# A change to a kernel

A Trainium2 kernel in raw Bass. Each change is traced through the code before it is run; then its result is given, and at the end why.

## The inputs

From the reference program:

~~~python
kernel_name = 'mk_hybrid_d2_jaxref_r8_bd36d2'
~~~

The reference program's inputs, by name, type and shape:

~~~text
L0_attn_a_hidden_states: float32 [16, 256, 128]
L0_attn_a_Wq: float32 [1024, 128]
L0_attn_a_bq: float32 [1024]
L0_attn_a_Wk: float32 [1024, 128]
L0_attn_a_bk: float32 [1024]
L0_attn_a_Wv: float32 [1024, 128]
L0_attn_a_bv: float32 [1024]
L0_attn_a_Wo: float32 [128, 1024]
L0_attn_a_bo: float32 [128]
L0_attn_b_w_qkv: float32 [128, 384]
L0_attn_b_w_out: float32 [128, 128]
L0_ffn_w_gate: int32 [384, 128]
L0_ffn_w_up: int32 [384, 128]
L0_ffn_w_down: int32 [128, 384]
L1_attn_a_w_attn: float32 [384, 128]
L1_attn_a_w_proj: float32 [128, 128]
L1_attn_b_Wq: float32 [128, 128]
L1_attn_b_bq: float32 [128]
L1_attn_b_Wk: float32 [128, 128]
L1_attn_b_bk: float32 [128]
L1_attn_b_Wv: float32 [128, 128]
L1_attn_b_bv: float32 [128]
L1_attn_b_Wo: float32 [128, 128]
L1_attn_b_bo: float32 [128]
L1_attn_b_U: float32 [8, 8]
L1_attn_b_V: float32 [8, 8]
L1_ffn_w_gate: float32 [352, 128]
L1_ffn_w_up: float32 [352, 128]
L1_ffn_w_down: float32 [128, 352]
~~~

## The kernel

This version passes the check below. Parts that the changes do not touch are left out, as marked.

~~~python
from contextlib import ExitStack
import concourse.bass as bass
import numpy as np
from concourse import mybir
F32 = mybir.dt.float32
F32R = mybir.dt.float32r
BF16 = mybir.dt.bfloat16
I32 = mybir.dt.int32
ACT = mybir.ActivationFunctionType
ALU = mybir.AluOpType
AX = mybir.AxisListType
P = 128
SEQS, TOK, DIM = 16, 256, 128
TILES = TOK // P
BATCH = SEQS
RING = 2
FIRST = 2
HEADS = 16
BIG_D = 64
BIG = HEADS * BIG_D
CHUNKS = BIG // P
# ... lines 22 to 32 left out
EPS = 1e-5
# ... lines 34 to 36 left out
GROUPS = 4
AHEAD = {"band": None, "causal": "ffn0", "chunk": "ffn0", "lowrank": "ffn1", "end": "ffn1"}
# ... lines 39 to 41 left out
UNITS = [(kind, b) for kind in (*ATTENTIONS, "end") for b in range(BATCH)]
SCORE_FILLS = {"band": 6, "causal": 6, "chunk": 2, "lowrank": 8}
EXP_FILLS = {"band": 2, "causal": 2, "chunk": 1, "lowrank": 2}
EXP_GROUPS = {"band": 4, "causal": 4, "chunk": 2, "lowrank": 4}
# ... lines 46 to 49 left out
def norm_steps(ahead):
    quantised = [("xq", i) for i in range(len(XQ_OPS))] if ahead == "ffn1" else []
    return [("xn", bool(ahead)), *quantised, ("xT", bool(ahead)), ("low", bool(ahead))]
def forward_steps(kind):
# ... lines 54 to 66 stand in the diff
            if j >= CAST_LAG:
                steps.append(("cast", j - CAST_LAG))
        return steps + [("v", 0), ("v", 1)]
    return steps + [("qk", 0), ("rope",), ("cast", 0), ("cast", 1), ("stack",), ("v", 0)]
def maxima_steps(kind):
    return [("score", i) for i in range(SCORE_FILLS[kind])] + [("parts",)] * (kind != "end")
def back_steps(kind):
    steps = [("nm",)]
    for g in range(EXP_GROUPS[kind] + 1):
        if g < EXP_GROUPS[kind]:
            steps += [("S", g, f) for f in range(EXP_FILLS[kind])]
        if g:
            steps.append(("V", g - 1))
# ... lines 80 to 94 stand in the diff
        "xT": [("pe", 0.22)],
        "low": [("act", 0.28), ("dve", 0.34)],
        "ffn": [("pe", 0.65), ("act", 0.91)] if i == 3 else [("pe", 0.97), ("act", 0.36)] if fp4
        else [("pe", 0.95), ("act", 0.49)] if i == 1 else [("pe", 0.48), ("act", 0.28)],
# ... lines 99 to 105 stand in the diff
        "qk": [("pe", 0.72), ("act", 0.85)] if big else [("pe", 0.72 if low else 1.43)],
        "rope": [("dve", 0.8)] if low else [("dve", 1.3), ("pool", 1.25)],
        "cast": [("act", 0.52)] if big else [("act", 0.52), ("pool", 1.1)],
# ... lines 109 to 112 left out
        "stack": [("sp", 7.6)],
        "v": [("pe", 1.4), ("act", 0.92)] if big else [("pe", 0.67), ("act", 0.28)],
        "score": [("pe", {"band": 0.78, "causal": 0.56 if i > 1 else 0.77, "chunk": 0.3, "lowrank": 0.24}.get(kind)), ("dve", 1.13)],
        "parts": [("pool", 1.0)],
        "nm": [("pe", 0.12), ("act", 0.28)],
        "S": [("pe", {"band": 0.99 if narrow else 1.74, "causal": 0.55 if narrow else 0.8, "chunk": 0.52, "lowrank": 0.48}.get(kind)),
              ("act", 0.49 if narrow else 0.92)],
        "V": [("pe", {"band": 2.24, "causal": 0.79, "chunk": 0.61, "lowrank": 1.13}.get(kind))]
        + ([("act", 0.77 if i == GROUPS - 1 else 0.49)] if big else [("act", 0.92)] * (step == LAST_V.get(kind))),
        "den": [("pe", 0.22), ("dve", 1.22)],
        "rden": [("pe", 0.12), ("act", 0.28)],
# ... lines 124 to 130 stand in the diff
    same = u and AHEAD[UNITS[u - 1][0]] == AHEAD[kind]
    if eng == "pe":
        if name == "fp4t":
            yield u, ("fp4q", step[1]), "dve"
        if name == "xT":
            yield u, ("xq", 1) if step[1] and AHEAD[kind] == "ffn1" else ("xn", step[1]), "pool"
# ... lines 137 to 140 left out
        if name == "down":
# ... lines 142 to 170 left out
    if eng == "dve":
# ... lines 172 to 189 left out
        if name == "sum" and step[1] >= 2:
            yield u, ("sum", step[1] - 2), "pool"
        elif name == "sum" and u:
            yield u - 1, ("sum", CHUNKS - 2 + step[1]), "pool"
        if name == "rope":
            yield u, ("qk", 0), "pe"
            if u > BATCH:
                yield u - 1, ("cast", 1), "pool"
        if step == ("score", 0) and u >= 2:
            yield u - 2, ("parts",), "pool"
        if name == "out" and kind in CONSTANT:
            yield u, ("bias",), "pool"
    if eng == "act":
        if kind == "band" and name == "qk" and step[1] >= 2:
            yield u, ("cos", step[1] - 2), "pool"
        elif kind == "band" and name == "qk" and u:
            yield u - 1, ("cos", CHUNKS - 2 + step[1]), "pool"
        if name == "low":
            yield u, ("xT", step[1]), "pe"
        if name == "cast" and kind == "band":
            yield u, ("sum", step[1]), "pool"
            if step[1] == 0 and u:
                yield u - 1, ("score", SCORE_FILLS["band"] - 1), "pe"
        elif step == ("cast", 0):
            yield u, ("rope",), "dve" if kind == "lowrank" else "pool"
            if u > BATCH:
                yield u - 1, ("stack",), "sp"
        elif step == ("cast", 1):
            yield u, ("cast", 0), "pool"
        if name == "v" and u == BATCH:
            yield u, ("clear",), "pool"
        elif name == "v" and u >= RING:
            yield u - RING, LAST_V[UNITS[u - RING][0]], "pe"
        if name == "S" and step[1] >= 2:
            yield u, ("V", step[1] - 2), "pe"
        elif name == "S" and u:
# ... lines 226 to 232 stand in the diff
                yield (u - 1, ("xq", 0), "dve") if step[1] and same and AHEAD[kind] == "ffn1" else (u - 1, ("xT", step[1]), "pe")
        if name == "parts":
# ... lines 235 to 253 left out
    if eng == "sp" and name == "stack":
        yield u, ("cast", 1), "pool"
        if u == BATCH:
            yield u, ("zero",), "pool"
        if u >= BATCH + RING:
# ... lines 259 to 261 left out
BACK_FILLS = ("nm", "S", "den", "rden", "scale", "ctx", "ctxT", "out")
FRONT_FILLS = ("xT", "ffn", "down", "qk", "v", "score", "fp4t")
ENGINES = ("pe", "act", "dve", "pool", "sp")
STAGES = ("tail", "finish", "forward", "operands", "maxima", "back")
SETTLE = {"pe": 0.18, "act": 0.12, "dve": 0.1, "pool": 0.08, "sp": 4.0}
WAKE = {"pe": 0.05, "act": 0.03, "dve": 0.03, "pool": 0.07, "sp": 0.1}
# ... lines 268 to 303 stand in the diff
        return kind != "band"
    if name == "qk":
        return kind in ("band", "lowrank")
    if name == "ffn":
        return step[1] == 2 and AHEAD[kind] == "ffn0"
    return name in ("xT", "down", "nm", "den", "rden", "ctx", "ctxT", "out")
def released_by(u, step):
    name, small = step[0], UNITS[u][0] != "band"
    if name in ("xT", "down"):
        return u, ({"xT": "low", "down": "res"}[name], *step[1:]), "dve"
# ... lines 314 to 320 left out
def queued():
    stages = {stage: [] for stage in STAGES}
    for u, (kind, _) in enumerate(UNITS):
        if kind != "band":
            stages["forward"] += [(u, step) for step in forward_steps(kind)]
            stages["finish"] += [(u, step) for step in finish_steps(kind)]
# ... lines 327 to 335 left out
    for stage, steps in stages.items():
        for u, step in steps:
            before_this = None
            for eng, time in work(UNITS[u][0], step):
                waits = [*needs(u, step, eng)] + [before_this] * (before_this is not None)
                queues[stage, eng].append((u, step, time, waits))
                before_this = (u, step, eng)
    earlier = {(u, step, eng): waits + [(*q[i - 1][:2], eng)] * (i > 0)
               for (_, eng), q in queues.items() for i, (u, step, _, waits) in enumerate(q)}
# ... lines 345 to 358 left out
def make_plan():
# ... lines 360 to 365 left out
    while left:
# ... lines 367 to 370 left out
        for eng in ENGINES:
            best = None
            for stage in STAGES:
                key = stage, eng
                if heads[key] == len(queues[key]):
                    continue
                u, step, time, waits = queues[key][heads[key]]
                if key not in ready:
                    if any(w not in done for w in waits):
                        continue
                    ready[key] = max((done[w] for w in waits), default=0.0) + WAKE[eng]
# ... lines 382 to 392 left out
        _, start, key = pick
        (stage, eng), (u, step, time, _) = key, queues[key][heads[key]]
# ... lines 395 to 410 left out
        free[eng] = start + time
        done[u, step, eng] = start + time + SETTLE[eng]
        order[eng].append(("back" if stage in ("back", "tail") else "front", u, step))
    return order, slots, max(free.values())
ORDER, SLOT, MODEL_END = make_plan()
def numbered(eng, half, wanted):
    keys = [(u, step) for h, u, step in ORDER[eng] if h == half and wanted(u, step)]
    return {key: i for i, key in enumerate(keys)}
def stats_numbered(eng):
# ... lines 420 to 432 stand in the diff
    ctx = ExitStack()
    with ctx:
        def sb(name, shape, dt=F32):
            return ctx.enter_context(nc.sbuf_tensor(name, shape, dt))
        def ps(name, shape):
            return ctx.enter_context(nc.psum_tensor(name, shape, F32))
        loop_sems = []
        def sem(name, kept=False):
            s = ctx.enter_context(nc.semaphore(name))
            if not kept:
                loop_sems.append(s)
            return s
# ... lines 445 to 452 left out
        eps = sb("eps", [P, TILES])
        rope = {"band": sb("rope_band", [P, 2, TOK]), "causal": sb("rope_causal", [P, 2, TOK]),
                "chunk": sb("rope_chunk", [P, 2, TOK])}
# ... lines 456 to 458 left out
        band_o = sb("band_o", [P, CHUNKS, DIM])
        small_qkv = {n: [sb(f"{n}_qkv{i}", [P, 5, P], F32R) for i in range(2)] for n in SMALL}
        small_o = {n: sb(f"{n}_o", [P, DIM]) for n in SMALL}
        low_bias = sb("low_bias", [P, 3])
        const_row = [sb(f"const_row{i}", [1, DIM]) for i in range(2)]
        const = {n: sb(f"const_{n}", [P, DIM]) for n in CONSTANT}
        int_gu = sb("int_gu", [P, H0C, 2, P], F32R)
        int_d = sb("int_d", [P, H0C, DIM])
# ... lines 467 to 474 stand in the diff
        xn_attn = sb("xn", [P, TILES, DIM])
# ... lines 476 to 496 left out
        rden = sb("rden", [P, TILES, HEADS])
        den_sb = sb("den_sb", [P, TOK])
        small_d = sb("small_d", [P, 2, TOK])
        ctxT = sb("ctxT", [P, CHUNKS, TOK])
# ... lines 501 to 529 left out
        scratch = nc.dram_tensor("scratch", [2, TERMS, P, TOK], BF16, kind="Internal").ap()
        x0_loaded = sem("x0_loaded", kept=True)
# ... lines 532 to 538 stand in the diff
        front_full = sem("front_full")
        back_full = sem("back_full")
# ... lines 541 to 571 left out
        dve_link = sem("dve_link")
# ... lines 573 to 578 left out
        def quantise(v, link, buffers, dst, src, n, keep, which, pieces=1):
# ... lines 580 to 633 left out
        def loaded(eng, *names):
            for n in names:
                eng.wait_ge(loads[a["loads"].index(n)], 16)
        def load_tokens(sp, b, landed):
            sp.dma_start(x[:, b], a["x"][b].rearrange("(t p) c -> p t c", p=P)).then_inc(landed, 16)
        with nc.Block() as block:
            @block.sync
            def _(sp):
                for n in a["loads"]:
                    if n in targets:
                        sp.dma_start(targets[n], a[n]).then_inc(loads[a["loads"].index(n)], 16)
# ... lines 645 to 651 left out
            def _(pool):
# ... lines 653 to 666 left out
            def _(act):
                loaded(act, "band_qk_a")
                nc.scalar.activation(qk_half(0, 0), st_qk[0], ACT.Copy).then_inc(set_high, 1)
                loaded(act, "band_v")
                nc.scalar.activation(band_v[0][:], st_v, ACT.Copy).then_inc(set_high, 1)
                loaded(act, "band_qk_b")
                nc.scalar.activation(qk_half(0, 1), st_qk[1], ACT.Copy).then_inc(set_high, 1)
                loaded(act, "small")
                for i, n in enumerate(("causal", "chunk")):
                    nc.scalar.activation(small_qkv[n][0][:], st_small[:, i], ACT.Copy).then_inc(set_high, 1)
# ... lines 677 to 679 left out
            def _(dve):
                linked = [0]
                def link(ins):
                    linked[0] += 1
                    ins.then_inc(dve_link, 1)
                    dve.wait_ge(dve_link, linked[0])
# ... lines 686 to 703 left out
                link(nc.vector.tensor_copy(small_o["lowrank"][:], slots[:, 0, 512:512 + P]))
# ... lines 705 to 707 left out
                for i in range(2):
                    nc.vector.tensor_tensor(const_row[i][:], slots[0:1, 1, 512 * i:512 * i + P], st_bo[:, i], ALU.add).then_inc(set_dve, 1)
# ... lines 710 to 713 left out
            def _(pe):
# ... lines 715 to 752 left out
        def released(eng, u, step):
            eng.wait_ge(slot_free[SLOT[u, step][1]], SLOT[u, step][2] + 1)
# ... lines 755 to 765 left out
        with nc.Block() as block:
            @block.sync
            def _(sp):
                def front_half(u, step):
                    kind, b = UNITS[u]
                    if kind == "end" and step == ("res",):
                        sp.wait_ge(x_final, b + 1)
                        sp.dma_start(out[b].rearrange("(t p) c -> p t c", p=P), x[:, b]).then_inc(stored, 16)
# ... lines 774 to 776 left out
                    sp.wait_ge(split_done, s + 1)
                    if s:
                        sp.wait_ge(stack_loaded, 64 * s)
# ... lines 780 to 782 left out
                    for t, n in ((0, 3), (3, 2), (5, 1)):
                        sp.dma_start(scratch[1, t:t + n].rearrange("t p n -> p t n"),
                                     parts[:, 0:n, 1, :]).then_inc(scratch_written, 16)
                    sp.wait_ge(scratch_written, WRITES * (s + 1))
                    sp.wait_ge(back_full, last_exp(max(u - RING, BATCH - RING) if s < RING else u - RING) + 1)
                    sp.wait_ge(stack_zeroed, 1)
                    for qk in range(2):
                        rows = scratch[qk].rearrange("t (d h) n -> (t d) h n", h=HEADS)
                        for half in range(2):
                            sp.dma_start(stack[qk][64 * half:64 * half + KROWS, b % RING],
                                         rows[:, half::2, :]).then_inc(stack_loaded, 16)
                walk("sp", front_half, None)
# ... lines 795 to 804 stand in the diff
                    linked[0] += 1
                    ins.then_inc(pool_link, 1)
                    pool.wait_ge(pool_link, linked[0])
                def norm(u, ahead):
                    b = UNITS[u][1]
                    xn = xn_ffn if ahead else xn_attn
                    if ahead and u == BATCH:
                        pool.wait_ge(pv_done, gbase[BATCH - RING + 1])
                    elif ahead and qbase[u]:
                        pool.wait_ge(xq_scaled, qbase[u])
                    elif u > BATCH * ahead:
# ... lines 816 to 823 stand in the diff
                    last = SCORE_FILLS[UNITS[u][0]] - 1
                    for i in range(max(0, last - SLOTS + 1), last + 1):
# ... lines 826 to 830 left out
                    link(nc.gpsimd.tensor_copy(p1, twice(src)))
                    link(nc.gpsimd.tensor_tensor(rest, src, p1[:, :, 0, :], ALU.subtract))
                    link(nc.gpsimd.tensor_copy(p2, twice(rest)))
                    nc.gpsimd.tensor_tensor(p3, twice(rest), p2, ALU.subtract).then_inc(nm_ready, 1)
                def clear_values():
                    pool.wait_ge(pv_done, gbase[BATCH])
                    link(nc.gpsimd.memset(small_va, 0.0))
                    nc.gpsimd.memset(small_va[:, :, :, :, SD:SD + 1].rearrange("p b t h d -> p (b t h) d"), 1.0).then_inc(values_clear, 1)
# ... lines 839 to 844 stand in the diff
                    if step == ("parts",):
                        negated_maxima(u)
                    if step == ("rope",) and kind != "lowrank":
                        pool.wait_ge(rope_ready, 2 * (sbase[u] + 1))
                        nc.gpsimd.tensor_tensor(small_r, small_r, small_d[:], ALU.add).then_inc(rot_ready, 1)
                    if step == ("bias",):
                        pool.wait_ge(xn_ready, 2 * (XN_NO[u, False] + 1))
                        nc.gpsimd.tensor_tensor(x[:, b], x[:, b], const[kind][:].unsqueeze(1).to_broadcast([P, TILES, DIM]),
                                                ALU.add).then_inc(const_added, 1)
                    if step == ("clear",):
                        clear_values()
                    if step == ("zero",):
                        pool.wait_ge(back_full, last_exp(BATCH - RING) + 1)
# ... lines 858 to 870 left out
                    if step[0] == "cos":
# ... lines 872 to 876 left out
                        nc.gpsimd.tensor_tensor(rope_part[:, c % 2, 0], biased[:, c % 2], rope["band"][:, 0:1, :].to_broadcast([P, 2, TOK]),
                                                ALU.mult).then_inc(cosine_ready, 1)
                    if step[0] == "sum":
# ... lines 880 to 886 left out
                        nc.gpsimd.tensor_tensor(band_r[:, b % RING, j], part[:, 0], part[:, 1], ALU.add).then_inc(band_sum, 1)
                    if kind in SMALL and step == ("cast", 0):
# ... lines 889 to 891 left out
                        nc.gpsimd.tensor_tensor(small_d[:], small_r, parts[:, 0], ALU.subtract).then_inc(rest1, 1)
                    if kind in SMALL and step == ("cast", 1):
                        s = sbase[u]
                        pool.wait_ge(cast2, s + 1)
# ... lines 896 to 907 stand in the diff
                    copy((xT_ffn if ahead else xT_attn)[0][:], slot(u, ("xT", ahead))[:, 0:TOK]).then_inc(xh_ready, 1)
                def ffn(u, i):
                    kind = AHEAD[UNITS[u][0]]
                    n, F = FRONT_NO[u, ("ffn", i)], slot(u, ("ffn", i))
                    if i < 3:
                        act.wait_ge(front_full, n + 1)
                        if kind == "ffn0":
# ... lines 915 to 917 left out
                            nc.scalar.activation(dst, gate, ACT.Tanh, scale=0.5 / 127.0).then_inc(th_ready, 1)
                        else:
                            nc.scalar.activation(th[i - 1][:, 0:HID1], F[:, 0:HID1], ACT.Tanh, scale=0.5).then_inc(th_ready, 1)
# ... lines 921 to 927 left out
                             F[0:H1C[2], :, 2 * P:3 * P]).then_inc(free_sem(u, ("ffn", i)), 1)
# ... lines 929 to 934 stand in the diff
                        high_part(u, step[1])
                    if kind == "band" and name == "qk":
# ... lines 937 to 941 left out
                        for qk in range(2):
                            nc.scalar.activation(biased[:, c % 2, qk], slot(u, step)[:, TOK * qk:TOK * (qk + 1)], ACT.Identity,
                                                 bias=bias_qk[:, j, qk:qk + 1]).then_inc(biased_ready, 1)
# ... lines 945 to 966 left out
                    if kind in SMALL and name == "v":
                        n = FRONT_NO[u, step]
                        act.wait_ge(front_full, n + 1)
                        if u == BATCH:
# ... lines 971 to 974 left out
                             slot(u, step)[:, 0:TOK].rearrange("p (t h d) -> p t h d", t=TILES, d=SD)).then_inc(free_sem(u, step), 1)
# ... lines 976 to 981 stand in the diff
                        copy((nmT if name == "nm" else rdT)[:], slot(u, step).bitcast(BF16)[:, 0:TOK]).then_inc(free_sem(u, step), 1)
                    if name == "S":
# ... lines 984 to 988 left out
                        nc.scalar.activation(probs[:, g % 2, step[2], :, 0:width],
                                             slot(u, step).rearrange("p (a n) -> p a n", a=2)[:, :, 0:width],
                                             ACT.Exp, scale=(BIG_D if kind == "band" else SD) ** -0.5).then_inc(free_sem(u, step), 1)
                    if name == "V":
# ... lines 993 to 996 left out
                        if kind == "band":
                            copy(ctxT[:, 2 * g:2 * g + 2, :], ctx_ps[:, 0, :].rearrange("p (c n) -> p c n", c=2)).then_inc(ctx_free, 1)
# ... lines 999 to 1003 left out
                        else:
                            copy(ctxT[:, 0:4, :].rearrange("p (a g) n -> p a (g n)", a=2), ctx_ps[:]).then_inc(ctx_free, 1)
                    if name == "ctxT":
                        n = BACK_NO[u, step]
                        act.wait_ge(back_full, n + 1)
                        copy(ctxT[:, 4, :], slot(u, step)[:, 0:TOK]).then_inc(free_sem(u, step), 1)
                walk("act", front_half, back_half)
            @block.vector
            def _(dve):
                linked = [0]
                def link(ins):
# ... lines 1015 to 1027 stand in the diff
                        dve.wait_ge(xq_ready, qbase[u])
                    quantise(nc.vector, link, tokens_q, None, xn_ffn.rearrange("p t c -> p (t c)"), TILES * DIM, 1.0, XQ_OPS[0])
                    dve.sem_inc(xq_scaled, 1)
                def low_part(u, ahead):
                    hi, lo = xT_ffn if ahead else xT_attn
                    dve.wait_ge(xh_ready, LOW_NO[u, ahead] + 1)
                    nc.vector.tensor_tensor(lo[:], slot(u, ("xT", ahead))[:, 0:TOK], hi[:], ALU.subtract).then_inc(free_sem(u, ("xT", ahead)), 1)
                def ffn(u, i):
# ... lines 1036 to 1040 left out
                    elif u == BATCH:
                        dve.wait_ge(band_sum, BATCH * CHUNKS)
                    else:
                        released(dve, u - 1, ("ffn", 2))
                        if AHEAD[UNITS[u - 1][0]] == "ffn0":
                            dve.wait_ge(front_full, FRONT_NO[u - 1, ("down",)] + 1)
# ... lines 1047 to 1056 left out
                    nc.vector.tensor_tensor(h_out, g_out, up, ALU.mult).then_inc(free_sem(u, ("ffn", i)), 1)
                def quantise_hidden(u, i):
# ... lines 1059 to 1063 left out
                    quantise(nc.vector, link, hidden_q, None, h1.rearrange("p t c -> p (t c)"), TILES * HID1, 0.5, QUANT_OPS[i])
                    if i == 1:
                        dve.sem_inc(hq_scaled, 1)
                def down(u):
                    n, b = FRONT_NO[u, ("down",)], UNITS[u][1]
                    dve.wait_ge(front_full, n + 1)
                    xb = x[:, b].rearrange("p t c -> p (t c)")
                    scale = 0.5 / 127.0 ** 3 if AHEAD[UNITS[u][0]] == "ffn0" else 0.5
                    nc.vector.scalar_tensor_tensor(xb, slot(u, ("down",))[:, 0:TOK], scale, xb, ALU.mult, ALU.add).then_inc(free_sem(u, ("down",)), 1)
                    released(dve, u, ("down",))
# ... lines 1074 to 1080 stand in the diff
                    t, h, heads, width = score_part(UNITS[u][0], step[1])
                    if u >= 2 and step[1] == 0:
# ... lines 1083 to 1087 left out
                def three_parts(out3, src, rest, done):
# ... lines 1089 to 1091 left out
                    link(nc.vector.tensor_copy(p1, twice(src)))
                    link(nc.vector.tensor_tensor(rest, src, p1[:, :, 0, :], ALU.subtract))
                    link(nc.vector.tensor_copy(p2, twice(rest)))
                    nc.vector.tensor_tensor(p3, twice(rest), p2, ALU.subtract).then_inc(done, 1)
                def front_half(u, step):
# ... lines 1097 to 1102 left out
                    if name == "xq" and step[1] == 0:
# ... lines 1104 to 1115 stand in the diff
                        j = step[1]
# ... lines 1117 to 1120 left out
                        for qk in range(2):
                            nc.vector.scalar_tensor_tensor(
                                sine_part[:, qk, :], slot(u, ("qk", j))[:, TOK * qk:TOK * (qk + 1)],
                                bias_qk[:, j, qk:qk + 1], rope["band"][:, 1, :], ALU.add, ALU.mult).then_inc(sine_ready, 1)
                        dve.wait_ge(sine_ready, 2 * (c + 1))
                        dve.sem_inc(free_sem(u, ("qk", j)), 1)
# ... lines 1127 to 1134 left out
                    if name == "rope":
# ... lines 1136 to 1139 left out
                        if kind == "lowrank":
# ... lines 1141 to 1143 left out
                            dve.sem_inc(free_sem(u, ("qk", 0)), 1)
                            dve.sem_inc(rot_ready, 1)
                        else:
                            F = slot(u, ("qk", 0)).rearrange("p (qk rot c) -> p rot qk c", qk=2, rot=2)
                            for i, products in enumerate((small_r, small_d[:])):
                                nc.vector.tensor_tensor(products, F[:, i], twice(rope[kind][:, i]), ALU.mult).then_inc(rope_ready, 1)
                            dve.wait_ge(rope_ready, 2 * (sbase[u] + 1))
                            dve.sem_inc(free_sem(u, ("qk", 0)), 1)
                    if name == "score":
                        maxima(u, step)
                    if name == "fp4q":
# ... lines 1155 to 1160 left out
                        quantise(nc.vector, link, weight_q, piece, piece, 3 * P if i < 2 else HID1, 1.0, range(9)).then_inc(weights_quantised, 1)
                    if name == "fp4t":
# ... lines 1163 to 1165 left out
                        if i < 2:
                            link(nc.vector.tensor_copy(fp4_gu[0][:, i, :], F[:, 0:HID1]))
                            nc.vector.tensor_tensor(fp4_gu[1][:, i, :], F[:, 0:HID1], fp4_gu[0][:, i, :], ALU.subtract).then_inc(free_sem(u, step), 1)
# ... lines 1169 to 1171 left out
                def back_half(u, step):
                    kind, b = UNITS[u]
                    name = step[0]
                    if name == "den":
                        n = BACK_NO[u, step]
                        dve.wait_ge(back_full, n + 1)
                        den = slot(u, step)[:, 0:TOK].rearrange("p (t j r) -> p t j r", t=TILES, j=4)[:, :, :, 0:GROUPS]
                        nc.vector.reciprocal(rden[:].rearrange("p t (g j) -> p t j g", g=GROUPS), den).then_inc(free_sem(u, step), 1)
                        released(dve, u, step)
                        three_parts(rd3, rden[:], nmx_r[:], rden_ready)
                    if name == "scale":
# ... lines 1183 to 1185 left out
                        nc.vector.tensor_tensor(part, slot(u, step).rearrange("p (c n) -> p c n", c=2)[:, :, 0:TOK], part, ALU.mult).then_inc(free_sem(u, step), 1)
                    if name == "ctx":
# ... lines 1188 to 1190 left out
                        link(nc.vector.reciprocal(rden[:, t, :], view[:, :, SD]))
                        nc.vector.tensor_tensor(ctxn[:, t, :].rearrange("p (h d) -> p h d", d=SD), view[:, :, 0:SD],
                                                rden[:, t, :].unsqueeze(2).to_broadcast([P, HEADS, SD]), ALU.mult).then_inc(free_sem(u, step), 1)
                    if name == "out":
                        n = BACK_NO[u, step]
                        if kind in CONSTANT:
                            dve.wait_ge(const_added, kbase[u] + 1)
                        dve.wait_ge(back_full, n + 1)
# ... lines 1199 to 1205 stand in the diff
                def mm(o, lhsT, rhs, start=True, stop=True, shared=False):
                    return nc.tensor.matmul(o, lhsT, rhs, start=start, stop=stop, skip_group_check=shared)
# ... lines 1208 to 1225 left out
                def transposed_norm(u, ahead):
# ... lines 1227 to 1229 left out
                    else:
                        pe.wait_ge(xn_ready, 2 * (XN_NO[u, ahead] + 1))
# ... lines 1232 to 1260 left out
                def down(u):
# ... lines 1262 to 1312 left out
                def row_scores(u, step):
# ... lines 1314 to 1324 left out
                    for h in range(h0, h0 + heads):
                        at = (h - h0) // 2 * width
                        o = bank(F, h)[:, at:at + width]
                        if kind == "band":
                            rows = slice(64 * (h % 2), 64 * (h % 2) + 64)
                            q, key = band_rb[rows, h // 2, 0], band_rb[rows, h // 2, 1]
                        else:
                            rows, hp = half_of(h)
                            q, key = stack[0][rows, b % RING, hp], stack[1][rows, b % RING, hp]
# ... lines 1334 to 1340 left out
                def scores(u, step):
                    kind, b = UNITS[u]
                    _, g, f = step
# ... lines 1344 to 1358 left out
                    for pair in zip(heads[0::2], heads[1::2]):
                        at = (pair[0] - heads[0]) // 2 * width
                        for h in pair:
                            if kind == "band":
                                rows = slice(64 * (h % 2), 64 * (h % 2) + 64)
                                q, key = band_r[rows, b % RING, h // 2, 0], band_r[rows, b % RING, h // 2, 1]
                            else:
                                rows, hp = half_of(h)
                                q, key = stack[0][rows, b % RING, hp], stack[1][rows, b % RING, hp]
# ... lines 1368 to 1560 left out
~~~

## The check

Each version is built for the chip and then run in the instruction-level simulator with its race detector on. The run must end, and the outputs must be finite and agree with the reference within bounds. A version can fail by a data race, a semaphore race, a deadlock, NaN or inf, wrong values, a read of memory that it has not written, or a refusal by the build. The simulator fills memory that was never written with NaN and refuses most reads of bytes that still belong to an earlier tile.

## Change 1, to the kernel above

~~~diff
--- before.py
+++ after.py
@@ -54,13 +54,13 @@
     return norm_steps(AHEAD[kind]) + [("ffn", 1), ("hid", 1), ("ffn", 2), ("hid", 2)]
 def finish_steps(kind):
     steps = [*(("quant", i) for i in range(len(QUANT_OPS))), ("ffn", 3)] if AHEAD[kind] == "ffn1" else []
-    return steps + [("down",), ("res",)]
+    return steps + [("down",), ("res",)] + [("var", False)] * (kind != "end")
 def operand_steps(kind):
     steps = norm_steps(None)
     if kind in CONSTANT:
         steps.insert(1, ("bias",))
     if kind == "band":
-        steps.insert(0, ("st",))
+        steps[0:0] = [("st",), ("var", False)]
         for j in range(CHUNKS + CAST_LAG):
             if j < CHUNKS:
                 steps += [("qk", j), ("sin", j), ("cos", j), ("sum", j)]
@@ -80,15 +80,16 @@
     return steps
 def tail_steps(kind):
     if kind == "band":
-        return [("den",), ("rden",), *(("scale", g) for g in range(GROUPS)), ("out",)]
-    return [("ctx", 0), ("ctx", 1), ("ctxT",), ("out",)]
+        return [("den",), ("rden",), *(("scale", g) for g in range(GROUPS)), ("out",), ("var", True)]
+    return [("ctx", 0), ("ctx", 1), ("ctxT",), ("out",), ("var", True)]
 def work(kind, step):
     name, i = step[0], step[-1] if len(step) > 1 else 0
     big, low, fp4 = kind == "band", kind == "lowrank", AHEAD[kind] == "ffn1"
     first = step[-1] == 0
     narrow = name == "S" and kind in ("band", "causal") and not first
     return {
-        "st": [("dve", 1.0), ("pool", 0.85)],
+        "st": [("act", 0.7), ("pool", 0.27)],
+        "var": [("act", 0.7), ("pool", 1.05)],
         "xn": [("pool", 0.8)],
         "xq": [[("dve", 1.94)], [("pool", 2.17)]][i % 2] if name == "xq" else [],
         "bias": [("pool", 0.75)],
@@ -99,7 +100,7 @@
         "hid": [("dve", 0.99 if fp4 else 1.32 if i == 1 else 0.79)],
         "quant": [[("dve", 1.48)], [("dve", 1.93)], [("pool", 4.84)]][i % 3] if name == "quant" else [],
         "down": [("pe", 1.34)],
-        "res": [("dve", 0.34), ("sp", 0.5)] if kind == "end" else [("dve", 1.35), ("pool", 0.85)],
+        "res": [("dve", 0.34), ("sp", 0.5)] if kind == "end" else [("dve", 0.36), ("act", 0.7), ("pool", 0.27)],
         "sin": [("dve", 0.85)],
         "cos": [("pool", 1.3)],
         "sum": [("dve", 0.74), ("pool", 1.21)],
@@ -124,7 +125,7 @@
         "scale": [("pe", 0.22), ("dve", 0.61)],
         "ctx": [("pe", 0.44), ("dve", 0.49)],
         "ctxT": [("pe", 0.22), ("act", 0.28)],
-        "out": [("pe", 3.7 if big else 0.5), ("dve", 1.35), ("pool", 0.85)],
+        "out": [("pe", 3.7 if big else 0.5), ("dve", 0.36), ("act", 0.7), ("pool", 0.27)],
     }[name]
 def needs(u, step, eng):
     kind, name = UNITS[u][0], step[0]
@@ -226,7 +227,7 @@
             yield u - 1, ("V", EXP_GROUPS[UNITS[u - 1][0]] - 2 + step[1]), "pe"
     if eng == "pool":
         if name == "xn":
-            yield (u - BATCH, ("out",), "pool") if step[1] else (u, ("st",) if kind == "band" else ("res",), "pool")
+            yield (u - BATCH, ("var", True), "pool") if step[1] else (u, ("var", False), "pool")
             if step[1] and u == BATCH:
                 yield BATCH - RING, LAST_V["band"], "pe"
             elif u > BATCH * step[1]:
@@ -268,36 +269,39 @@
 HALVES_SWAPPED = [(i + 16) % 32 for i in range(32)]
 LEAD = {
     "pe": {
-        "tail": {"band": -0.181, "causal": 0.211, "chunk": -0.624, "lowrank": 30.842},
-        "finish": {"causal": 24.547, "chunk": -0.484, "lowrank": 0.317, "end": 0.071},
-        "forward": {"causal": -0.087, "chunk": -0.054, "lowrank": -0.14, "end": 0.117},
-        "operands": {"band": -0.036, "causal": 43.838, "chunk": 9.009, "lowrank": 57.929},
-        "maxima": {"band": -0.053, "causal": 0.159, "chunk": 2.772, "lowrank": -0.533},
-        "back": {"band": 0.122, "causal": -0.15, "chunk": -1.439, "lowrank": -0.418},
+        "tail": {"band": 0.0, "causal": 0.0, "chunk": 0.0, "lowrank": 0.0, "end": 0.0},
+        "finish": {"band": 0.0, "causal": 0.0, "chunk": 0.0, "lowrank": 0.0, "end": 0.0},
+        "forward": {"band": 0.0, "causal": 0.0, "chunk": 0.0, "lowrank": 0.0, "end": 0.0},
+        "operands": {"band": 0.0, "causal": 0.0, "chunk": 0.0, "lowrank": 0.0, "end": 0.0},
+        "maxima": {"band": 0.0, "causal": 0.0, "chunk": 0.0, "lowrank": 0.0, "end": 0.0},
+        "back": {"band": 0.0, "causal": 0.0, "chunk": 0.0, "lowrank": 0.0, "end": 0.0},
     },
     "act": {
-        "tail": {"band": 27.299, "causal": -7.961, "chunk": -0.315, "lowrank": 7.35},
-        "finish": {"lowrank": 13.171, "end": 46.586},
-        "forward": {"causal": 38.525, "chunk": 1.487, "lowrank": 24.367, "end": -1.044},
-        "operands": {"band": -0.084, "causal": -0.578, "chunk": 1.958, "lowrank": -2.254},
-        "back": {"band": -0.72, "causal": -0.046, "chunk": -24.516, "lowrank": -25.517},
+        "tail": {"band": 0.0, "causal": 0.0, "chunk": 0.0, "lowrank": 0.0, "end": 0.0},
+        "finish": {"band": 0.0, "causal": 0.0, "chunk": 0.0, "lowrank": 0.0, "end": 0.0},
+        "forward": {"band": 0.0, "causal": 0.0, "chunk": 0.0, "lowrank": 0.0, "end": 0.0},
+        "operands": {"band": 0.0, "causal": 0.0, "chunk": 0.0, "lowrank": 0.0, "end": 0.0},
+        "maxima": {"band": 0.0, "causal": 0.0, "chunk": 0.0, "lowrank": 0.0, "end": 0.0},
+        "back": {"band": 0.0, "causal": 0.0, "chunk": 0.0, "lowrank": 0.0, "end": 0.0},
     },
     "dve": {
-        "tail": {"band": 27.331, "causal": -18.292, "chunk": 3.69, "lowrank": 24.723},
-        "finish": {"causal": -13.857, "chunk": -1.046, "lowrank": -8.067, "end": 2.233},
-        "forward": {"causal": 9.142, "chunk": -0.116, "lowrank": -0.566, "end": 2.069},
-        "operands": {"band": -44.201, "causal": 21.23, "chunk": -0.803, "lowrank": 57.046},
-        "maxima": {"band": 7.214, "causal": 11.021, "chunk": 26.922, "lowrank": 24.769},
+        "tail": {"band": 0.0, "causal": 0.0, "chunk": 0.0, "lowrank": 0.0, "end": 0.0},
+        "finish": {"band": 0.0, "causal": 0.0, "chunk": 0.0, "lowrank": 0.0, "end": 0.0},
+        "forward": {"band": 0.0, "causal": 0.0, "chunk": 0.0, "lowrank": 0.0, "end": 0.0},
+        "operands": {"band": 0.0, "causal": 0.0, "chunk": 0.0, "lowrank": 0.0, "end": 0.0},
+        "maxima": {"band": 0.0, "causal": 0.0, "chunk": 0.0, "lowrank": 0.0, "end": 0.0},
+        "back": {"band": 0.0, "causal": 0.0, "chunk": 0.0, "lowrank": 0.0, "end": 0.0},
     },
     "pool": {
-        "tail": {"band": 3.079, "causal": -24.546, "chunk": -9.491, "lowrank": -20.859},
-        "finish": {"causal": -45.82, "chunk": -10.64, "lowrank": -9.416, "end": -4.387},
-        "forward": {"causal": -30.611, "chunk": 29.139, "lowrank": -1.604, "end": 10.999},
-        "operands": {"band": -7.914, "causal": -22.093, "chunk": 26.823, "lowrank": 19.366},
-        "maxima": {"band": 18.491, "causal": 11.081, "chunk": 40.808, "lowrank": 46.72},
+        "tail": {"band": 0.0, "causal": 0.0, "chunk": 0.0, "lowrank": 0.0, "end": 0.0},
+        "finish": {"band": 0.0, "causal": 0.0, "chunk": 0.0, "lowrank": 0.0, "end": 0.0},
+        "forward": {"band": 0.0, "causal": 0.0, "chunk": 0.0, "lowrank": 0.0, "end": 0.0},
+        "operands": {"band": 0.0, "causal": 0.0, "chunk": 0.0, "lowrank": 0.0, "end": 0.0},
+        "maxima": {"band": 0.0, "causal": 0.0, "chunk": 0.0, "lowrank": 0.0, "end": 0.0},
+        "back": {"band": 0.0, "causal": 0.0, "chunk": 0.0, "lowrank": 0.0, "end": 0.0},
     },
 }
-PER_UNIT = 0.0348
+PER_UNIT = 0.005
 def narrow(kind, step):
     name = step[0]
     if name == "v":
@@ -420,13 +424,19 @@
     keys = [(u + BATCH * (step == ("out",)), step == ("out",)) for _, u, step in ORDER[eng]
             if step in (("st",), ("out",)) or step == ("res",) and UNITS[u][0] != "end"]
     return {key: i for i, key in enumerate(keys)}
+def vars_numbered(eng):
+    keys = [(u + BATCH * step[1], step[1]) for _, u, step in ORDER[eng] if step[0] == "var"]
+    return {key: i for i, key in enumerate(keys)}
 FRONT_NO = numbered("pe", "front", lambda u, step: step[0] in FRONT_FILLS)
 BACK_NO = numbered("pe", "back", lambda u, step: step[0] in BACK_FILLS)
 XN_NO = {(u, step[1]): i for (u, step), i in numbered(
     "pool", "front", lambda u, step: step[0] == "xn").items()}
 LOW_NO = {(u, step[1]): i for (u, step), i in numbered("act", "front", lambda u, step: step[0] == "low").items()}
-VAR_NO = stats_numbered("dve")
-RSTD_NO = stats_numbered("pool")
+ADD_NO = stats_numbered("dve")
+SUM_NO = stats_numbered("act")
+MEAN_NO = stats_numbered("pool")
+SQUARE_NO = vars_numbered("act")
+RSTD_NO = vars_numbered("pool")
 def before(u, count):
     return sum(count.get(kind, 0) for kind, _ in UNITS[:u])
 def build(nc, a, out):
@@ -467,8 +477,10 @@
         fp4_gu = [sb(f"fp4_gu{i}", [P, 2, HID1], F32R) for i in range(2)]
         fp4_d = sb("fp4_d", [P, 3, DIM])
         x = sb("x", [P, BATCH, TILES, DIM])
-        stats6 = sb("stats6", [P, TILES, 6])
-        mean_var = sb("mean_var", [P, BATCH, TILES, 2])
+        unread = sb("unread", [P, TILES, DIM])
+        sums = sb("sums", [P, BATCH, TILES])
+        squares = sb("squares", [P, BATCH, TILES])
+        neg_mean = sb("neg_mean", [P, BATCH, TILES])
         var_eps = sb("var_eps", [P, BATCH, TILES])
         rstd = sb("rstd", [P, BATCH, TILES])
         fp4_raw = sb("fp4_raw", [P, 6 * P + HID1])
@@ -532,7 +544,10 @@
         x_loaded = sem("x_loaded", kept=True)
         x_final = sem("x_final")
         stored = sem("stored")
-        var_ready = sem("var_ready")
+        sum_added = sem("sum_added")
+        sum_ready = sem("sum_ready")
+        mean_ready = sem("mean_ready")
+        square_ready = sem("square_ready")
         rstd_ready = sem("rstd_ready")
         xn_ready = sem("xn_ready")
         const_added = sem("const_added")
@@ -795,10 +810,14 @@
                 sp.wait_ge(stored, 16 * BATCH)
             @block.gpsimd
             def _(pool):
+                def mean(u, ahead):
+                    b = UNITS[u][1]
+                    pool.wait_ge(sum_ready, 2 * (SUM_NO[u, ahead] + 1))
+                    nc.gpsimd.tensor_scalar(neg_mean[:, b], sums[:, b], -1.0 / DIM, None, ALU.mult).then_inc(mean_ready, 1)
                 def root(u, ahead):
                     b = UNITS[u][1]
-                    pool.wait_ge(var_ready, 2 * (VAR_NO[u, ahead] + 1))
-                    link(nc.gpsimd.tensor_tensor(var_eps[:, b], mean_var[:, b, :, 1], eps[:], ALU.add))
+                    pool.wait_ge(square_ready, 2 * (SQUARE_NO[u, ahead] + 1))
+                    link(nc.gpsimd.tensor_scalar(var_eps[:, b], squares[:, b], 1.0 / DIM, EPS, ALU.mult, ALU.add))
                     nc.gpsimd.tensor_tensor(rstd[:, b], var_eps[:, b], minus_half[:], ALU.pow).then_inc(rstd_ready, 1)
                 linked = [0]
                 def link(ins):
@@ -816,8 +835,8 @@
                         pool.wait_ge(front_full, FRONT_NO[u - 1, ("xT", ahead)] + 1)
                     pool.wait_ge(rstd_ready, RSTD_NO[u, ahead] + 1)
                     for t in range(TILES):
-                        nc.gpsimd.tensor_scalar(xn[:, t, :], x[:, b, t, :], mean_var[:, b, t, 0:1],
-                                                rstd[:, b, t:t + 1], ALU.subtract, ALU.mult).then_inc(xn_ready, 1)
+                        nc.gpsimd.tensor_scalar(xn[:, t, :], x[:, b, t, :], neg_mean[:, b, t:t + 1],
+                                                rstd[:, b, t:t + 1], ALU.add, ALU.mult).then_inc(xn_ready, 1)
                 def negated_maxima(u):
                     def twice(v):
                         return v.unsqueeze(2).to_broadcast([P, TILES, 2, HEADS])
@@ -839,6 +858,8 @@
                 def front_half(u, step):
                     kind, b = UNITS[u]
                     if step == ("st",) or kind not in ("band", "end") and step == ("res",):
+                        mean(u, False)
+                    if step == ("var", False):
                         root(u, False)
                     if step[0] == "xn":
                         norm(u, step[1])
@@ -896,12 +917,40 @@
                         nc.gpsimd.tensor_tensor(parts[:, 2], small_d[:], parts[:, 1], ALU.subtract).then_inc(split_done, 1)
                 def back_half(u, step):
                     if step == ("out",):
+                        mean(u + BATCH, True)
+                    if step == ("var", True):
                         root(u + BATCH, True)
                 walk("pool", front_half, back_half)
             @block.scalar
             def _(act):
                 def copy(dst, src):
                     return nc.scalar.activation(dst, src, ACT.Copy)
+                made = {"sum": 0, "square": 0}
+                def unread_free():
+                    if made["sum"]:
+                        act.wait_ge(sum_ready, 2 * made["sum"])
+                    if made["square"]:
+                        act.wait_ge(square_ready, 2 * made["square"])
+                def token_sums(u, ahead):
+                    b = UNITS[u][1]
+                    if UNITS[u][0] != "band":
+                        act.wait_ge(sum_added, ADD_NO[u, ahead] + 1)
+                    elif b == 0:
+                        act.wait_ge(x0_loaded, 16 * FIRST)
+                    elif b == FIRST:
+                        act.wait_ge(x_loaded, 16 * (BATCH - FIRST))
+                    unread_free()
+                    made["sum"] += 1
+                    for t in range(TILES):
+                        nc.scalar.activation(unread[:, t], x[:, b, t, :], ACT.Copy, accum_out=sums[:, b, t:t + 1]).then_inc(sum_ready, 1)
+                def token_squares(u, ahead):
+                    b = UNITS[u][1]
+                    act.wait_ge(mean_ready, MEAN_NO[u, ahead] + 1)
+                    unread_free()
+                    made["square"] += 1
+                    for t in range(TILES):
+                        nc.scalar.activation(unread[:, t], x[:, b, t, :], ACT.Square, bias=neg_mean[:, b, t:t + 1],
+                                             accum_out=squares[:, b, t:t + 1]).then_inc(square_ready, 1)
                 def high_part(u, ahead):
                     n = FRONT_NO[u, ("xT", ahead)]
                     act.wait_ge(front_full, n + 1)
@@ -929,6 +978,10 @@
                 def front_half(u, step):
                     kind, b = UNITS[u]
                     name = step[0]
+                    if name == "st" or name == "res":
+                        token_sums(u, False)
+                    if name == "var":
+                        token_squares(u, False)
                     if name == "ffn":
                         ffn(u, step[1])
                     if name == "low":
@@ -976,6 +1029,10 @@
                 def back_half(u, step):
                     kind, b = UNITS[u]
                     name = step[0]
+                    if name == "out":
+                        token_sums(u + BATCH, True)
+                    if name == "var":
+                        token_squares(u + BATCH, True)
                     if name in ("nm", "rden"):
                         n = BACK_NO[u, step]
                         act.wait_ge(back_full, n + 1)
@@ -1015,13 +1072,6 @@
                     linked[0] += 1
                     ins.then_inc(dve_link, 1)
                     dve.wait_ge(dve_link, linked[0])
-                def stats(b):
-                    for t in range(TILES):
-                        linked[0] += 1
-                        nc.vector.bn_stats(stats6[:, t, :], x[:, b, t, :]).then_inc(dve_link, 1)
-                    dve.wait_ge(dve_link, linked[0])
-                    for t in range(TILES):
-                        nc.vector.bn_aggr(mean_var[:, b, t, :], stats6[:, t, :]).then_inc(var_ready, 1)
                 def quantise_tokens(u):
                     dve.wait_ge(xn_ready, 2 * (XN_NO[u, True] + 1))
                     if qbase[u]:
@@ -1074,7 +1124,7 @@
                     if UNITS[u][0] == "end":
                         dve.sem_inc(x_final, 1)
                     else:
-                        stats(b)
+                        dve.sem_inc(sum_added, 1)
                 def twice(table):
                     return table.unsqueeze(1).to_broadcast([P, 2, TOK])
                 def maxima(u, step):
@@ -1104,12 +1154,6 @@
                         quantise_tokens(u)
                     if name == "res":
                         down(u)
-                    if name == "st":
-                        if b == 0:
-                            dve.wait_ge(x0_loaded, 16 * FIRST)
-                        if b == FIRST:
-                            dve.wait_ge(x_loaded, 16 * (BATCH - FIRST))
-                        stats(b)
                     if name == "low":
                         low_part(u, step[1])
                     if name == "sin":
@@ -1199,7 +1243,7 @@
                         xb = x[:, b].rearrange("p t c -> p (t c)")
                         nc.vector.tensor_tensor(xb, slot(u, step)[:, 0:TOK], xb, ALU.add).then_inc(free_sem(u, step), 1)
                         released(dve, u, step)
-                        stats(b)
+                        dve.sem_inc(sum_added, 1)
                 walk("dve", front_half, back_half)
             @block.tensor
             def _(pe):
~~~

### Trace

1. The hunks in order.
   - `finish_steps`, `operand_steps` and `tail_steps` gain `("var", …)` after `res`, `st` and `out`.
   - `work`: `st`, `res` and `out` now run on act and pool (`res` and `out` after a dve part); `var` is act 0.7, then pool 1.05.
   - `needs`: only pool's `xn` changes, from `st`/`res`/`out` to `var`.
   - `LEAD` becomes all zeros and `PER_UNIT` 0.005.
   - Numberings ADD_NO, SUM_NO, MEAN_NO, SQUARE_NO and RSTD_NO replace VAR_NO and the old RSTD_NO.
   - Buffers `unread`, `sums`, `squares` and `neg_mean` replace `stats6` and `mean_var`. Four semaphores replace `var_ready`.
   - Pool gains `mean`, and `root` and `norm` are rewritten. Act gains `token_sums` and `token_squares`. Dve loses `stats` and `st`.

2. Arithmetic. `neg_mean` is `sums * (-1/128)`. The Square activation with `bias=neg_mean` sums (x − mean)². `root` forms `squares/128 + EPS`, then the power −0.5. `norm` adds `neg_mean` and multiplies by `rstd`. This is the layer norm. The Trainium skill's ScalarE page gives `func(scale * in + bias)`, with a `[128,1]` pointer bias and an accumulator output; `neg_mean[:, b, t:t+1]` is such a bias. All operands are fp32 in SBUF, so Pool touches no PSUM.

3. Space. Per partition `unread` takes 2·128·4 = 1024 B and three `[P,16,2]` tables take 384 B. `stats6` (48 B) and `mean_var` (256 B) go. Growth is 1104 B; the total cannot be formed from the printed lines.

4. Can two activations collide on `unread`? `unread_free` waits for `sum_ready >= 2*made["sum"]` and the same for squares. On the first trip both counts are 0. After sum 0 the next user waits for 2, after sum 1 for 4, and so on. The two `t` trips write separate columns. No overlap remains, and `sum_ready` cannot reach 2(n+1) through a later sum's first increment.

5. Are the waits removed with dve's `st` replaced? `x0_loaded` at b = 0 and `x_loaded` at b = FIRST moved to act's `token_sums`, which now makes the first read of band's `x`. `ADD_NO` comes from dve's order, where `st` no longer occurs, so it counts `res` and `out`, exactly the steps that do `dve.sem_inc(sum_added, 1)`. That increment follows `released(dve, u, step)`, which waits for the x-writing instruction. The read of `x` is ordered.

6. Indices. `token_sums(u + BATCH, True)` reaches u + 16 ≤ 79 of 80 units. `vars_numbered` makes key `(u+16, True)` for a tail `var`, and `root(u + BATCH, True)` looks up the same key. For kind "end", `res` has only dve and sp work, so act's `res` branch never meets it.

7. Reuse of `neg_mean[:, b]`. The True mean of the same b is written after `sum_ready`, after `sum_added`, after dve's `out`, which hangs on the PE chain from that unit's `xn`. The `norm` that read the old value is behind that chain. `bias` alters `x` only after `xn_ready`, which follows `rstd_ready`, `square_ready` and so the Square reads.

8. The issue order on each engine comes from `make_plan`, so, for that order to be sure not to deadlock, every real wait on a planned step of another engine must follow from planned dependencies, directly or through others. Real waits of a `var`: act waits `mean_ready >= MEAN_NO + 1`, set by pool's part of `st`/`res`/`out`; pool waits `square_ready`. Is the first in the plan?
   - `waits = [*needs(u, step, eng)] + [before_this]…`. Act is the first engine of `"var": [("act", 0.7), ("pool", 1.05)]`, so `before_this` is None.
   - The act branch of `needs` is printed whole, from `if eng == "act":` to `if eng == "pool":`. It has tests for qk, low, cast, v and S, and none for `var`.
   - So the planner sees act's `var` with no wait on pool's mean. Only act's own stage queue puts it after act's sum.

9. Does queue order alone save it? Act's sum ends at T. The planner can start act's `var` at once and end it at T + 0.7, then plan further act work. Pool's mean is ready at T + 0.12 + 0.07, but only if pool is free. Pool has steps of 1.0 to 2.17 (`parts`, `cos`, `xq`) and a 4.84 `quant`. While pool is planned as busy, act's later steps X complete in the model, and pool steps Y that need X become ready beside the pending mean.

10. A trace of such an order. Act: sum of `res` u, `var` u, then sum of `out` u′ for an older unit, ending at T + 1.4. Pool is in a 2.17 `xq` begun just before T + 0.19, so it frees near T + 2.3. Both mean(u), stage finish, and mean(u′), stage tail, are ready. The printed scan goes through `STAGES` with tail first, leads are all zero, and u′ < u under a per-unit term; part of the comparison is left out. If tail wins, pool's order is mean(u′), mean(u).
   - At run time act stands at `act.wait_ge(mean_ready, MEAN_NO[u, False] + 1)`.
   - Pool stands in mean(u′) at `pool.wait_ge(sum_ready, 2 * (SUM_NO[u′+16, True] + 1))`, whose increments sit behind act's blocked `var`.
   - Neither moves.

   A pool root(u′) chosen before mean(u), with its square behind `var` u on act, closes the same cycle, as does any cast or `cos` fed by a later act step.

11. Could an existing planned wait prevent this? Pool's `var` follows its own mean in the pool queue, and pool's `xn` needs pool's `var`. Both order pool against itself, not act's `var` against pool's mean. Lines 345 to 358 and the choice rule are not printed, so the exact order cannot be worked out. Tail, finish and operands contend on pool for 64 units plus the ahead norms, with pool heavily loaded, so an inversion in at least one place is likely.

12. Semaphore races: each new semaphore has one incrementing engine and increasing wait values. `mean_ready` increments all come from Pool, one per mean, with the `MEAN_NO` order taken from Pool's own order.

13. Weighing. Arithmetic, memory ordering and counts hold. The one fault found is a real cross-engine wait, act's square on pool's mean, that the planner does not know. An order in which pool reaches a step needing later act work before that mean would stop both engines for ever. It depends on unprinted choices, so it is likely rather than certain. The forecast is a deadlock.

Verdict before the run: it deadlocks (chance of passing: 30 in 100).

### Result

The version deadlocked.

~~~text
DeadlockException: Deadlock detected!
simulate(): machine quiescent with 12 timeline(s) still parked — deadlock:
  Core 0: ACT waits for PL, PL waits for ACT.
  Core 0: ACT is stuck at I-6527 (EventSemaphore, just before kernel.py:952): mean_ready (Sem106) is 32 and must be >= 34. PL I-2282 (TensorScalarPtr, kernel.py:816) would add 1, but PL is stuck at it; 95 more instructions would add to it.
  Core 0: PL is stuck at I-2282 (TensorScalarPtr, kernel.py:816): sum_ready (Sem105) is 66 and must be >= 68. ACT I-6533 (Activation, kernel.py:945) would add 1, but comes 4 instructions after I-6527, where ACT is stuck; 189 more instructions would add to it.
  Core 0: SP is stuck at I-267 (EventSemaphore, just before kernel.py:796): split_done (Sem135) is 1 and must be >= 2. PL I-2327 (TensorTensor, kernel.py:917) would add 1, but comes 27 instructions after I-2282, where PL
~~~

## Trying a fix

Steps 8 and 10 found it. ACT I-6527 is the square's wait, `mean_ready` 32 against 34. PL I-2282 is a different mean, `sum_ready` 66 against 68, fed by ACT I-6533 behind I-6527. SP only waits behind PL; its line is cut. `needs` must name Pool's mean.

~~~diff
--- before.py
+++ after.py
@@ -208,4 +208,6 @@
         if name == "low":
             yield u, ("xT", step[1]), "pe"
+        if name == "var":
+            yield u, ("out",) if step[1] else ("st",) if kind == "band" else ("res",), "pool"
         if name == "cast" and kind == "band":
             yield u, ("sum", step[1]), "pool"
~~~

The planner now places every act `var` after Pool's mean for the same tokens, so act cannot stand before an order that Pool cannot reach. Pool's mean and root already wait on act through `before_this`. No count or buffer changes. The whole order is planned anew, with zero leads, so another dependency missing from the left-out part of `needs` could still show. The remaining waits that the change adds are covered, which makes a pass likely. Chance of passing: 85 in 100.

The patched version passed the check.

The run confirms the forecast: with the line in `needs`, the run in the simulator ends without a deadlock. The patched version was not run on a chip. The patch cures the fault, since the planned dependency is the wait that `token_squares` makes. It gives up only those planned orders in which act's `var` precedes Pool's mean, and keeps the whole change.

## Why change 1 failed

The rule follows from the printed code of `make_plan`: for the issue orders to be sure not to deadlock, every runtime wait on a planned step of another engine must follow from planned dependencies, directly or through others. A wait that the planner does not know may still be met, but only by the luck of the order. Before the change this wait did not exist: dve's `stats` preceded pool's `root` within one step, and `before_this` gave the planner that link.

A chip would hang too: the Trainium skill's hang page names unsatisfiable semaphore waits as a cause.

The trace in hindsight. The forecast was right. Step 8 decided it and holds. The inversion drawn in step 10 is the reported one; the message does not say which units or stages are involved.

Recounted: 1104 B growth holds. Means total 64 + 64 = 128, and 32 + 1 + 95 = 128; sum increments 66 + 1 + 189 = 256.

Step 12's "increasing wait values" is false. Pool waits for `sum_ready` 68 in the mean numbered 32, while the sum of the mean numbered 33 lies before ACT's blocked `var`, among the 33 done, so the next mean's wait is at most 66. That alone does no harm, since a count already reached satisfies a smaller wait, but it is a trace of the inverted order.

Steps 10 and 11 rested on the unprinted choice rule, and step 11 called an inversion likely; the result settles that one occurred. The patched version keeps the zeroed `LEAD` and passes, so zero leads alone do not bring the deadlock about. Whether they were needed for it in the failing version was not run.

To carry over. When a step in a planned schedule gains a runtime wait on another engine, check that the planner's dependencies for the waiting engine include that wait or imply it through others. A first engine in a step's list inherits no wait from the previous step on another engine.
